# A change to a kernel

A Trainium2 kernel in raw Bass. Each change is traced through the code before it is run; then its result is given, and at the end why.

## The inputs

From the reference program:

~~~python
kernel_name = 'mk_gnn_resnorm_d2_gnn_r8_1f0eac'
~~~

The reference program's inputs, by name, type and shape:

~~~text
x: float32 [6250, 256]
src: int32 [206250]
dst: int32 [206250]
L0_gnn_Wq: float32 [256, 256]
L0_gnn_Wk: float32 [256, 256]
L0_gnn_Wv: float32 [256, 256]
L0_gnn_O_w: float32 [256, 256]
L0_gnn_O_b: float32 [256]
L0_gnn_ln1_w: float32 [256]
L0_gnn_ln1_b: float32 [256]
L0_gnn_f1_w: float32 [256, 512]
L0_gnn_f1_b: float32 [512]
L0_gnn_f2_w: float32 [512, 256]
L0_gnn_f2_b: float32 [256]
L0_gnn_ln2_w: float32 [256]
L0_gnn_ln2_b: float32 [256]
L0_gnn_gru_w_ih: float32 [256, 768]
L0_gnn_gru_w_hh: float32 [256, 768]
L0_gnn_gru_b_ih: float32 [768]
L0_gnn_gru_b_hh: float32 [768]
L1_gnn_W: float32 [256, 256]
L1_gnn_a: float32 [512]
~~~

## The kernel

This version passes the check below. Parts that the changes do not touch are left out, as marked.

~~~python
from contextlib import ExitStack, contextmanager
import numpy as np
import concourse.bass as bass
from concourse import mybir
F32 = mybir.dt.float32
F32R = mybir.dt.float32r
BF16 = mybir.dt.bfloat16
F16 = mybir.dt.float16
I32 = mybir.dt.int32
ALU = mybir.AluOpType
ACT = mybir.ActivationFunctionType
AX = mybir.AxisListType
P = 128
N_NODES = 6250
N_EDGES = 206250
D = 256
KC = D // P
N_HEADS = 8
D_HEAD = D // N_HEADS
D_FFN = 2 * D
FC = D_FFN // P
TILES = -(-N_NODES // P)
GROUP = 7
GROUPS = TILES // GROUP
HALF = GROUP * P // 2
ROWS = TILES * P
TRASH = ROWS
EROW = 16
SLOTS = 1
EDGE_TILES = -(-(N_EDGES + SLOTS * P) // (EROW * P)) * EROW
EDGES = EDGE_TILES * P
HT = D + 2
EPS = 1e-5
# ... lines 34 to 40 stand in the diff
assert TILES == GROUPS * GROUP and GROUPS % 2 == 1
def before(g, n, slots):
    return GROUP * g + max(0, n - slots + 1)
def upto(g, n):
    return GROUP * g + n + 1
def tile_rows(g, n):
    return bass.ds(g * (GROUP * P) + n * P, P)
class Kit:
# ... lines 49 to 51 left out
    def sb(self, name, shape, dt=F32):
        return self.ctx.enter_context(self.nc.sbuf_tensor(name, shape, dt))
    def ps(self, name, shape, dt=F32):
        return self.ctx.enter_context(self.nc.psum_tensor(name, shape, dt))
    def sem(self, name):
        self.sems.append(self.ctx.enter_context(self.nc.semaphore(name)))
        return self.sems[-1]
# ... lines 59 to 61 left out
    def stage(self, last=False):
        with ExitStack() as ctx:
# ... lines 64 to 67 left out
            with self.nc.Block() as block:
                @block.gpsimd
                def _(pool):
                    numbers = sorted(sem.num for sem in kit.sems)
                    first = numbers[0]
                    for n, following in zip(numbers, numbers[1:] + [None]):
                        if following != n + 1:
                            pool.sem_clear(range(first, n + 1))
# ... lines 76 to 88 stand in the diff
    return c
def split_rows(ap):
    return ap.rearrange("(k p) n -> p k n", p=P)
class UpdateWeights:
    FIRST_WORDS = KC * D + 4 * D + 4 * KC + KC * D_FFN + FC
    def __init__(self, nc, kit, tmp, w):
        def sb(name, shape):
            return tmp.enter_context(nc.sbuf_tensor(name, shape, F32))
        self.w = w
        self.wo, self.rows, self.norms = sb("wo", [P, KC, D]), sb("rows", [P, 4, D]), sb("norms", [P, 2, 2, KC])
        self.f1, self.f1_b = sb("f1", [P, KC, D_FFN]), sb("f1_bias", [P, FC])
        self.f2, self.gru, self.w1 = sb("f2", [P, FC, D]), sb("gru", [P, KC, 4 * D]), sb("w1", [P, KC, HT])
# ... lines 101 to 106 stand in the diff
    def load_first(self, nc, sp):
        sp.dma_start(self.wo[:], split_rows(self.w["O_w"])).then_inc(self.first_in, 16)
        for j, name in enumerate(("O_b", "ln1_w", "ln1_b", "f2_b")):
            sp.dma_start(self.rows[:, j, :], self.w[name].partition_broadcast(P)).then_inc(self.first_in, 16)
        for j, name in enumerate(("ln1_w", "ln1_b", "ln2_w", "ln2_b")):
            with nc.allow_non_contiguous_dma("a few hundred norm weights, once"):
                sp.dma_start(self.norms[:, j // 2, j % 2, :], self.w[name].rearrange("(m p) -> p m", p=P)).then_inc(self.first_in, 16)
        sp.dma_start(self.f1[:], split_rows(self.w["f1_w"])).then_inc(self.ffn_in, 16)
        with nc.allow_non_contiguous_dma("a few hundred bias values, once"):
            sp.dma_start(self.f1_b[:], self.w["f1_b"].rearrange("(m p) -> p m", p=P)).then_inc(self.ffn_in, 16)
    def load_rest(self, nc, sp):
        for name, dst in (("f2_w", self.f2[:]), ("gru_w_hh", self.whh), ("L1_W", self.w1[:, :, 0:D]),
# ... lines 119 to 121 left out
        for name, dst in (("gru_b_ih", self.bih), ("gru_b_hh", self.bhh)):
            with nc.allow_non_contiguous_dma("a few hundred bias values, once"):
                sp.dma_start(dst[:], self.w[name].rearrange("(m p) -> p m", p=P)).then_inc(self.rest_in, 16)
    def fold(self, nc, dve):
        dve.wait_ge(self.rest_in, self.REST)
        g = self.gru
# ... lines 128 to 133 stand in the diff
                nc.vector.tensor_tensor(self.junk, self.w1[:, k, 0:D], self.a[:, j * D:(j + 1) * D], ALU.mult).then_inc(self.folded, 1)
                n += 1
                dve.wait_ge(self.folded, n)
                nc.vector.tensor_reduce(self.w1[:, k, D + j:D + j + 1], self.junk, AX.X, ALU.add).then_inc(self.folded, 1)
# ... lines 138 to 142 left out
def tile_steps(eng, step, delay):
    for T in range(PASS):
        step(T, T % QUAD)
    with eng.Fori(1, LAST_TILE // PASS) as i:
# ... lines 147 to 150 left out
def attention_rows(nc, kit, c, w, x, x1_out, dst, pairs, found, chunk, parts):
    with ExitStack() as tmp:
        def sb(name, shape, dt=F32):
            return tmp.enter_context(nc.sbuf_tensor(name, shape, dt))
        def ps(name, shape):
            return tmp.enter_context(nc.psum_tensor(name, shape, F32))
# ... lines 157 to 167 left out
        mx, sm, rs = (sb(s, [P, 2, N_HEADS]) for s in ("score_max", "prob_sum", "prob_rsum"))
# ... lines 169 to 176 left out
        shifted, exped = kit.sem("scores_shifted"), kit.sem("scores_exped")
        summed, inverted, probs = kit.sem("probs_summed"), kit.sem("probs_inverted"), kit.sem("probs_ready")
        av_ready, x1_ready = kit.sem("av_products_ready"), kit.sem("x1_ready")
        x1_summed, weighted = kit.sem("x1_summed"), kit.sem("values_weighted")
        LEFT = N_HEADS - 2
        x1_stored = [kit.sem(f"x1_stored{n}") for n in range(QUAD)]
        high, low = kit.sem("x1_high"), kit.sem("x1_low")
# ... lines 184 to 196 left out
        with nc.Block() as block:
# ... lines 198 to 256 left out
            def _(act):
                def step(T, u):
                    t, s = T - 6, u % 2
                    if is_tile(t):
                        act.wait_ge(less_high, T - 5)
                        nc.scalar.activation(part(1, t), x1_sum[:, s:s + 1, 0:D], ACT.Copy,
                                             scale=X1_SCALE * LOW_SCALE).then_inc(low, 1)
# ... lines 264 to 287 left out
                    if is_tile(t):
# ... lines 289 to 294 left out
                        nc.scalar.activation(part(0, t), x1_sum[:, q % 2:q % 2 + 1, 0:D], ACT.Copy,
                                             scale=X1_SCALE).then_inc(high, 1)
# ... lines 297 to 373 left out
def hold(eng, sem, value, least=1):
    if isinstance(value, int):
        eng.wait_ge(sem, value)
        return
    value = eng.snap(eng.to_reg(value))
    eng.wait_ge(sem, least)
    eng.wait_ge(sem, value)
def group_rows(g):
    return bass.ds(g * (GROUP * P), GROUP * P)
def order(steps):
    out = []
    for step in steps.split():
        name, at = step.split(":")
        shift = 1 if at.endswith("+1") else -1 if at.endswith("-1") else 0
# ... lines 388 to 391 left out
        for name, n, shift in steps:
# ... lines 393 to 421 left out
def update_rows(nc, kit, c, w, x, x1, agg, xmid_out, table_out, over, st_kept, flagged, norm_sems, prefetch):
    with ExitStack() as tmp:
        def sb(name, shape, dt=F32):
            return tmp.enter_context(nc.sbuf_tensor(name, shape, dt))
        def ps(name, shape):
            return tmp.enter_context(nc.psum_tensor(name, shape, F32))
        weights = UpdateWeights(nc, kit, tmp, w)
        at, xb, h1, hb, h2 = (sb(f"u_{s}", [P, GROUP, D]) for s in ("attn", "x_plus_bias", "h1", "h1_plus_bias", "h2"))
        bk, xm = sb("u_gru_rows", [P, GROUP, D]), sb("u_xmid", [P, GROUP, D])
# ... lines 431 to 434 left out
        stats = sb("u_stats", [P, nc.vector.BN_STATS_DIM])
        mv = [sb(f"u_mean_var{w}", [P, GROUP, 2]) for w in range(3)]
        ve, rs = ([sb(f"u_{s}{w}", [P, GROUP]) for w in range(3)] for s in ("var_eps", "rstd"))
        ends, wide = sb("u_st_ends", [P, 3]), sb("u_st_wide", [1, 2])
# ... lines 439 to 442 left out
        tp, mo, hf = ps("u_tp", [P, 2, 512]), ps("u_mo", [P, 2, 512]), ps("u_hf", [P, 4, 512])
        x_in, message_in = kit.sem("u_x_loaded"), kit.sem("u_x1_and_agg_loaded")
        xmid_stored, table_stored = kit.sem("xmid_stored"), kit.sem("table_stored")
# ... lines 446 to 453 left out
        stats_ready, mean_ready = norm_sems["stats"], norm_sems["mean"]
        var_ready, rstd_ready = ([kit.sem(f"u_{s}{w}") for w in range(2)] + [norm_sems[s]] for s in ("var", "rstd"))
# ... lines 456 to 459 left out
        st_ends, st_largest, st_turned = (kit.sem("st_" + s) for s in ("ends", "largest", "turned"))
        REL, GQ = 2 * FC, 2 * KC
# ... lines 462 to 468 left out
        def sync(sp):
# ... lines 470 to 480 left out
            for g in range(GROUPS):
# ... lines 482 to 492 left out
                if g == 1:
                    sp.wait_ge(table_stored, 16 * 2)
                    flag = sp.value_load(c["flag"][0:1, 0:1], min_val=0, max_val=1)
# ... lines 496 to 499 left out
        def tensor(pe):
# ... lines 501 to 534 left out
            for g, what, n in in_order(UPDATE_TENSOR):
# ... lines 536 to 546 left out
                elif what == "f1":
                    half, m = n // FC, n % FC
# ... lines 549 to 552 left out
                elif what == "f2":
                    pe.wait_ge(relued, REL * g + (FC if n < 3 else REL))
                    if (g, n) == (0, 0):
                        pe.wait_ge(weights.rest_in, weights.REST)
# ... lines 557 to 560 left out
                elif what == "gate":
                    q, slot = n // 4, n % 4
                    half, m = q // KC, q % KC
                    pe.wait_ge(evacuated["h2"], upto(g, 3 if half == 0 else GROUP - 1))
                    if (g, n) == (0, 0):
                        pe.wait_ge(weights.folded, weights.FOLDED)
                    half_matmul(g, what, n, weights.gru, slot * D + m * P, h2T, half, gates_summed)
                elif what == "gru":
# ... lines 569 to 572 left out
                    for k in range(KC):
                        last = nc.tensor.transpose(tp[:, use % 2, k * P:(k + 1) * P], nT[:, k, n * P:(n + 1) * P], c["ident"][:])
                    last.then_inc(turned[what], 1)
                elif what == "xmid":
                    pe.wait_ge(xm_ready, upto(g, n))
                    turn(g, what, n, xm)
                else:
# ... lines 580 to 585 stand in the diff
            act.wait_ge(over, 1)
            def copied(g, what, n, dst):
                act.wait_ge(turned[what], upto(g, n))
                nc.scalar.copy(dst, tp[:, TURN_AT[g, what, n] % 2, 0:D].rearrange("p (k c) -> p k c", k=KC)).then_inc(
                    evacuated[what], 1)
            def scaled(g, what, n, dst, norm):
                act.wait_ge(turned[what], upto(g, n))
                for k in range(KC):
                    last = nc.scalar.activation(dst[:, k, n * P:(n + 1) * P], tp[:, TURN_AT[g, what, n] % 2, k * P:(k + 1) * P],
                                                ACT.Identity, bias=weights.norms[:, norm, 1, k:k + 1],
                                                scale=weights.norms[:, norm, 0, k:k + 1])
                last.then_inc(evacuated[what], 1)
            for g, what, n in in_order(UPDATE_SCALAR):
# ... lines 599 to 602 left out
                elif what == "h1":
                    if g:
                        act.wait_ge(f1_summed, REL * (g - 1) + (FC if n < 3 else REL))
                    elif n == 0:
                        act.wait_ge(weights.first_in, weights.FIRST)
                    scaled(g, what, n, h1T, 0)
                elif what == "relu":
                    half, m = n // FC, n % FC
                    act.wait_ge(f1_summed, REL * g + n + 1)
                    if g:
                        act.wait_ge(f2_summed, upto(g - 1, 3 if half == 0 else GROUP - 1))
                    elif n == 0:
                        act.wait_ge(weights.ffn_in, weights.FFN)
                    nc.scalar.activation(gT[:, m, half * HALF:(half + 1) * HALF], hf[:, HALF_AT[g, "f1", n] % 4, 0:HALF], ACT.Relu,
                                         bias=weights.f1_b[:, m:m + 1]).then_inc(relued, 1)
# ... lines 618 to 621 left out
                elif what == "sigmoid":
                    q, slot = n // 2, n % 2
                    half, m = q // KC, q % KC
# ... lines 625 to 629 left out
                    nc.scalar.activation((rT, zT)[slot][:, m, half * HALF:(half + 1) * HALF],
                                         hf[:, HALF_AT[g, "gate", 4 * q + slot] % 4, 0:HALF], ACT.Sigmoid,
                                         bias=weights.brz[:, slot * KC + m:slot * KC + m + 1]).then_inc(gates, 1)
                elif what == "tanh":
                    half, m = n // KC, n % KC
# ... lines 635 to 654 left out
        def gpsimd(pool):
            pool.wait_ge(over, 1)
            def rstd(g, which, n):
                pool.wait_ge(var_ready[which], upto(g, n))
                nc.gpsimd.tensor_tensor(rs[which][:, n:n + 1], ve[which][:, n:n + 1], c["half"][:], ALU.pow).then_inc(
                    rstd_ready[which], 1)
# ... lines 661 to 683 left out
        def vector(dve):
# ... lines 685 to 693 left out
            def normalise(g, which, n, dst, src, ready):
                dve.wait_ge(rstd_ready[which], upto(g, n))
                nc.vector.tensor_scalar(dst, src, mv[which][:, n, 0:1], rs[which][:, n:n + 1], ALU.subtract, ALU.mult).then_inc(ready, 1)
            rows_done = 0
            for g, what, n in in_order(UPDATE_VECTOR):
# ... lines 699 to 724 left out
                elif what == "reset":
                    half, m = n // KC, n % KC
                    cols = slice(half * HALF, (half + 1) * HALF)
# ... lines 728 to 732 left out
                    nc.vector.scalar_tensor_tensor(out=nT[:, m, cols], in0=hf[:, new_hidden, 0:HALF], scalar=weights.bhh[:, 4 + m:5 + m],
                                                   in1=rT[:, m, cols], op0=ALU.add, op1=ALU.mult).then_inc(reset_applied, 1)
                    dve.wait_ge(reset_applied, GQ * g + n + 1)
                    nc.vector.tensor_tensor(nT[:, m, cols], nT[:, m, cols], hf[:, new_in, 0:HALF], ALU.add).then_inc(new_pre, 1)
                elif what == "blend":
                    half, m = n // KC, n % KC
                    cols = slice(half * HALF, (half + 1) * HALF)
                    done = GQ * g + n + 1
                    dve.wait_ge(new_ready, done)
                    dve.wait_ge(gates, 2 * done)
                    nc.vector.tensor_tensor(rT[:, m, cols], h2T[:, m, cols], nT[:, m, cols], ALU.subtract).then_inc(z_applied, 1)
                    dve.wait_ge(z_applied, 2 * done - 1)
                    nc.vector.tensor_tensor(rT[:, m, cols], rT[:, m, cols], zT[:, m, cols], ALU.mult).then_inc(z_applied, 1)
                    dve.wait_ge(z_applied, 2 * done)
                    nc.vector.tensor_tensor(nT[:, m, cols], rT[:, m, cols], nT[:, m, cols], ALU.add).then_inc(o_ready, 1)
# ... lines 748 to 751 left out
                else:
# ... lines 753 to 755 left out
                    normalise(g, 2, n, xm[:, n, :], bk[:, n, :], xm_ready)
            dve.wait_ge(st_kept, GROUPS)
            both = c["st"][:].rearrange("p t k -> p (t k)")
            nc.vector.tensor_reduce(ends[:, 0:1], both, AX.X, ALU.max).then_inc(st_ends, 1)
            nc.vector.tensor_reduce(ends[:, 1:2], both, AX.X, ALU.min).then_inc(st_ends, 1)
            dve.wait_ge(st_ends, 2)
# ... lines 762 to 768 stand in the diff
            nc.vector.tensor_tensor(c["flag"][:], c["flag"][:], wide[:, 1:2], ALU.max).then_inc(flagged, 1)
        return {"sync": sync, "tensor": tensor, "scalar": scalar, "gpsimd": gpsimd, "vector": vector}
class EdgeWalk:
    def __init__(self, kit, tmp, nc, name, weighted, bank, like=None):
        def sb(what, shape, dt=F32):
            return tmp.enter_context(nc.sbuf_tensor(f"{name}_{what}", shape, dt))
        self.weighted, self.cols = weighted, HT if weighted else D
# ... lines 776 to 778 left out
        self.rows, self.old, self.recv = sb("rows", [P, self.cols]), sb("old", [P, self.cols]), sb("recv", [P, HT])
# ... lines 780 to 783 left out
        self.to_f, self.to = sb("to_f", [P, 1]), sb("to", [P, 1], I32)
        self.sums = bank
# ... lines 786 to 849 left out
def edge_walk_pool(nc, pool, k, table, out):
    nc.gpsimd.memset(k.old[:], 0.0).then_inc(k.s_zeroed, 1)
    nc.gpsimd.iota(k.trash[:], [[0, 1]], base=TRASH, channel_multiplier=1,
                   allow_small_or_imprecise_dtypes=True).then_inc(k.s_consts, 1)
    nc.gpsimd.memset(k.below[:], 1.0).then_inc(k.s_below_set, 1)
    pool.wait_ge(k.s_below_set, 1)
    nc.gpsimd.affine_select(out=k.below[:], in_=k.below[:], compare_op=ALU.is_gt, fill=0.0, base=0,
                            pattern=[[-1, P]], channel_multiplier=1).then_inc(k.s_consts, 1)
    pool.wait_ge(k.s_cleared, 16 * ((ROWS + P) // P))
    with pool.Fori(0, EDGE_TILES) as t:
        hold(pool, k.s_idx_in, t * 48 + 48)
        nc.gpsimd.indirect_dma_start(k.rows[:], None, table, bass.IndirectOffsetOnAxis(ap=k.gat[:, 0:1], axis=0)) \
            .then_inc(k.s_rows_in, 16)
        if k.weighted:
            nc.gpsimd.indirect_dma_start(k.recv[:], None, table, bass.IndirectOffsetOnAxis(ap=k.seg[:, 0:1], axis=0)) \
                .then_inc(k.s_recv_in, 16)
        hold(pool, k.s_to_ready, t + 1)
        nc.gpsimd.indirect_dma_start(k.old[:], None, out, bass.IndirectOffsetOnAxis(ap=k.to[:, 0:1], axis=0)) \
            .then_inc(k.s_old_in, 16)
        hold(pool, k.s_added, t + 1)
        nc.gpsimd.indirect_dma_start(out, bass.IndirectOffsetOnAxis(ap=k.to[:, 0:1], axis=0), k.old[:], None) \
            .then_inc(k.s_stored, 16)
        hold(pool, k.s_stored, t * 16 + 16)
# ... lines 873 to 922 left out
CHUNKS = -(-ROWS // (2 * WINDOW * P)) * 2
# ... lines 924 to 944 left out
        self.high = memory.sb("e_high", [P, REACH], I32)
# ... lines 946 to 971 left out
    def sb(name, shape, dt=F32):
        return held.sb(name, shape, dt)
# ... lines 974 to 981 left out
    real, late = held.sb("e_real", [P, CHUNKS]), held.sb("e_late", [P, CHUNKS])
    next_one, wrap = held.sb("e_next_one", [P, P]), held.sb("e_wrap", [P, P])
    ones, bad, verdict = held.sb("e_ones", [P, 1]), held.sb("e_bad", [P, 2]), held.sb("e_verdict", [1, 1])
# ... lines 985 to 990 left out
    split, found_stored, ends_loaded = kit.sem("e_split"), kit.sem("e_found_stored"), kit.sem("e_ends_loaded")
# ... lines 992 to 1082 left out
        nc.vector.tensor_copy(c["flag"][:], verdict[:])
# ... lines 1084 to 1109 left out
def count_and_sum(nc, kit, c, x1_parts, dst, src, x1, agg, counts, pairs, found, chunk, over, prefetch):
    with ExitStack() as tmp:
        def sb(name, shape, dt=F32):
            return tmp.enter_context(nc.sbuf_tensor(name, shape, dt))
# ... lines 1114 to 1118 left out
        sums = sb("b_sums", [P, 2, D])
        pcnt = tmp.enter_context(nc.psum_tensor("b_pcounts", [P, 2, BATCH, STRIDE], F32))
        pagg = tmp.enter_context(nc.psum_tensor("b_pagg", [P, 2, 512], F32))
        walk = EdgeWalk(kit, tmp, nc, "l0", False, pagg[:, 0, :])
        picked, split = kit.sem("b_chunk_picked"), kit.sem("b_chunk_split")
# ... lines 1124 to 1145 left out
        def sync(sp):
            flag = sp.value_load(c["flag"][0:1, 0:1], min_val=0, max_val=1)
# ... lines 1148 to 1182 left out
        def gpsimd(pool):
            flag = pool.value_load(c["flag"][0:1, 0:1], min_val=0, max_val=1)
# ... lines 1185 to 1213 left out
        def vector(dve):
            flag = dve.value_load(c["flag"][0:1, 0:1], min_val=0, max_val=1)
# ... lines 1216 to 1263 left out
        def tensor(pe):
            flag = pe.value_load(c["flag"][0:1, 0:1], min_val=0, max_val=1)
# ... lines 1266 to 1294 left out
        def scalar(act):
            flag = act.value_load(c["flag"][0:1, 0:1], min_val=0, max_val=1)
            with act.If(flag == 0):
                def step(s, k, i, build, use):
                    o = 1 - k
                    for b in range(BATCHES if build else 0):
# ... lines 1301 to 1306 left out
                        nc.scalar.copy(c16[:, k, :, rows].rearrange("p t (j w) -> p t j w", w=WINDOW), counted).then_inc(kept, 1)
                    if use:
                        act.wait_ge(summed, s)
                        act.wait_ge(sums_stored[o], 16 * i)
                        nc.scalar.activation(sums[:, o, :], pagg[:, o, 0:D], ACT.Copy, scale=1.0 / X1_SCALE).then_inc(half_kept, 1)
                steps(act, step)
            with act.Else():
                edge_walk_scalar(nc, act, walk)
# ... lines 1315 to 1340 stand in the diff
        stats_ready, mean_ready, var_ready, rstd_ready = (norm_sems[s] for s in ("stats", "mean", "var", "rstd"))
        NORMS, LAST_NORMS = 3 * TILES, TILES
        spread, s_ready, exp_t = (kit.sem("d_" + s) for s in ("s_spread", "s_ready", "exp_t"))
        sums_in = kit.sem("d_sums_loaded")
        one_set, high_ready, low_ready = (kit.sem("d_" + s) for s in ("one_set", "rows_high", "rows_low"))
        tab_in = [kit.sem(f"d_table_loaded{k}") for k in range(2)]
        per = 512 // P
# ... lines 1348 to 1357 stand in the diff
        def groups(eng, body):
            body(0, False)
# ... lines 1360 to 1372 stand in the diff
        def spread_cols(q):
            return slice(q * per * P, min((q + 1) * per, TILES) * P)
        def load_rows(sp, g):
            sp.dma_start(staged[g % 2][:], table[g * cols:(g + 1) * cols, :].rearrange("(r p) c -> p r c", p=P)) \
                .then_inc(tab_in[g % 2], 16)
        def load_counts(sp, J, t):
            sp.dma_start_transpose(cnt[:, t % GROUP, :].rearrange("p (h l) -> p h l", l=P),
                                   counts[t * P:(t + 1) * P, bass.ds(J * cols, cols)]).then_inc(cnt_in[t % GROUP], 16)
# ... lines 1381 to 1386 left out
        def sync(sp):
            sp.wait_ge(flagged, 1)
            flag = sp.value_load(c["flag"][0:1, 0:1], min_val=0, max_val=1)
            with sp.If(flag == 0):
                def store(J):
                    sp.wait_ge(ready, J * GROUP + GROUP)
                    sp.dma_start(out[bass.ds(J * cols, cols), :].rearrange("(r p) c -> p r c", p=P),
                                 y[:, :, 0:D]).then_inc(stored, 16)
                def body(J, finish):
                    for t in range(TILES):
# ... lines 1397 to 1403 left out
                        if t == TILES - GROUP:
# ... lines 1405 to 1408 left out
                            sp.dma_start(xm[:, :, 0:D], xmid[bass.ds(J * cols, cols), :].rearrange("(r p) c -> p r c", p=P)) \
                                .then_inc(xm_in, 16)
                groups(sp, body)
                for r in range(GROUP):
                    row = ((GROUPS - 1) * GROUP + r) * P
                    sp.wait_ge(ready, (GROUPS - 1) * GROUP + r + 1)
                    sp.dma_start(out[row:row + P, :], y[:, r, 0:D]).then_inc(stored, 16)
                sp.wait_ge(stored, 16 * (GROUPS - 1 + GROUP))
            with sp.Else():
                edge_walk_sync(nc, sp, walk, src, dst, sums)
                sp.wait_ge(walk.s_stored, 16 * EDGE_TILES)
                def rows(J):
                    at = bass.ds(J * cols, cols)
                    sp.dma_start(y[:, :, 0:D + 1], sums[at, 0:D + 1].rearrange("(r p) c -> p r c", p=P)).then_inc(sums_in, 16)
                    sp.dma_start(xm[:, :, 0:D], xmid[at, :].rearrange("(r p) c -> p r c", p=P)).then_inc(xm_in, 16)
                    sp.wait_ge(ready, J * GROUP + GROUP)
                    sp.dma_start(out[at, :].rearrange("(r p) c -> p r c", p=P), y[:, :, 0:D]).then_inc(stored, 16)
                rows(0)
                with sp.Fori(1, GROUPS) as J:
                    sp.wait_ge(stored, 16 * J)
                    rows(J)
                sp.wait_ge(stored, 16 * GROUPS)
        def vector(dve):
            def add_and_stats(J, r, part=0):
                n = J * GROUP + r + 1
                dve.wait_ge(inverted, 2 * J + 2 * part + 2)
                dve.wait_ge(xm_in, 16 * J + 16)
                nc.vector.scalar_tensor_tensor(out=y[:, r, 0:D], in0=y[:, r, 0:D], scalar=rd[:, r:r + 1],
                                               in1=xm[:, r, 0:D], op0=ALU.mult, op1=ALU.add).then_inc(added, 1)
                dve.wait_ge(added, n)
                nc.vector.bn_stats(stats[:], y[:, r, 0:D]).then_inc(stats_ready, 1)
                hold(dve, stats_ready, NORMS + n)
# ... lines 1441 to 1446 stand in the diff
                                        ALU.mult).then_inc(ready, 1)
            dve.wait_ge(flagged, 1)
            flag = dve.value_load(c["flag"][0:1, 0:1], min_val=0, max_val=1)
            with dve.If(flag == 0):
                def set_ones(g):
                    dve.wait_ge(tab_in[g % 2], 16 * (g // 2) + 16)
                    nc.vector.memset(staged[g % 2][:, :, D], 1.0).then_inc(one_set, 1)
                def rows_low(m):
                    dve.wait_ge(high_ready, m + 1)
                    nc.vector.scalar_tensor_tensor(out=low[:, m, :], in0=staged[m // GROUP % 2][:, m % GROUP, :],
                                                   scalar=t_scale[:, m:m + 1], in1=high[:, m, :], op0=ALU.mult,
                                                   op1=ALU.subtract).then_inc(low_ready, 1)
                set_ones(0)
                def invert_last(part, r0, r1):
                    dve.wait_ge(kept, (GROUPS - 1) * GROUP + r1)
                    nc.vector.tensor_scalar(rd[:, r0:r1], y[:, r0:r1, D], TINY, None, ALU.max).then_inc(inverted, 1)
                    dve.wait_ge(inverted, 2 * (GROUPS - 1) + 2 * part + 1)
                    nc.vector.reciprocal(rd[:, r0:r1], rd[:, r0:r1]).then_inc(inverted, 1)
                def invert(J):
                    dve.wait_ge(kept, J * GROUP + GROUP)
                    nc.vector.tensor_scalar(rd[:], y[:, :, D], TINY, None, ALU.max).then_inc(inverted, 1)
                    dve.wait_ge(inverted, 2 * J + 1)
# ... lines 1469 to 1506 stand in the diff
                    for r in range(r0, r1):
                        add_and_stats(GROUPS - 1, r, part)
                        if r >= 1:
                            normalise(GROUPS - 1, r - 1)
                normalise(GROUPS - 1, GROUP - 1)
            with dve.Else():
                edge_walk_vector(nc, dve, walk)
                with dve.Fori(0, GROUPS) as J:
                    dve.wait_ge(sums_in, 16 * J + 16)
                    nc.vector.tensor_scalar(y[:, :, 0:D], y[:, :, 0:D], 0.0, None, ALU.max).then_inc(kept, 1)
                    nc.vector.tensor_scalar(rd[:], y[:, :, D], TINY, None, ALU.max).then_inc(inverted, 1)
                    dve.wait_ge(inverted, 2 * J + 1)
                    nc.vector.reciprocal(rd[:], rd[:]).then_inc(inverted, 1)
                    dve.wait_ge(kept, J + 1)
                    for r in range(GROUP):
                        add_and_stats(J, r)
                    for r in range(GROUP):
                        normalise(J, r)
        def keep_spread(act, q):
# ... lines 1526 to 1536 stand in the diff
            flag = act.value_load(c["flag"][0:1, 0:1], min_val=0, max_val=1)
            with act.If(flag == 0):
                def round_rows(m):
                    act.wait_ge(one_set, m // GROUP + 1)
                    act.wait_ge(exp_t, 2)
                    nc.scalar.activation(high[:, m, :], staged[m // GROUP % 2][:, m % GROUP, :], ACT.Copy,
                                         scale=t_scale[:, m:m + 1]).then_inc(high_ready, 1)
                for m in range(2):
                    round_rows(m)
                def keep(J):
                    act.wait_ge(stored, 16 * J)
                    for r in range(GROUP):
                        if r < GROUP - 1:
                            act.wait_ge(done, J * (GROUP - 1) + r + 1)
# ... lines 1551 to 1566 stand in the diff
                            if late_spread(t - 2):
                                keep_spread(act, late_spread(t - 2))
                            if t + ROWS_AHEAD < TILES:
                                round_rows(t + ROWS_AHEAD)
                groups(act, body)
                keep(GROUPS - 1)
            with act.Else():
                edge_walk_scalar(nc, act, walk)
# ... lines 1575 to 1590 stand in the diff
            for t in range(q * per, min(TILES, (q + 1) * per)):
                col = t % per * P
                last = nc.tensor.matmul(acc[:, GROUP, col:col + P], c["st"][:, t, 0:1].broadcast_to([P, P]), c["ident"][:],
                                        start=True, stop=True)
            last.then_inc(spread, 1)
        def tensor(pe):
            for q in range(FIRST):
                spread_sources(pe, q)
            pe.wait_ge(flagged, 1)
# ... lines 1600 to 1606 stand in the diff
                def body(J, together=TOGETHER):
                    for t in range(together):
# ... lines 1609 to 1622 stand in the diff
                            if r == GROUP - 1:
                                last.then_inc(used, 1)
                        if r < GROUP - 1:
                            last.then_inc(done, 1)
                body(0)
                with pe.Fori(0, (GROUPS - 3) // 2) as i:
                    for k in range(2):
                        body(2 * i + 1 + k)
                body(GROUPS - 2)
                body(GROUPS - 1, LAST_TOGETHER)
            with pe.Else():
                edge_walk_tensor(nc, pe, walk)
# ... lines 1635 to 1637 left out
def build(nc, a, out):
# ... lines 1639 to 1643 left out
    table = scratch("node_table", [ROWS, HT])
    agg, sums = scratch("agg", [ROWS + P, D]), scratch("sums", [ROWS + P, HT])
# ... lines 1646 to 1648 left out
        kit = Kit(nc, ctx)
# ... lines 1650 to 1659 left out
                norm_sems = {s: k.sem(f"rows_{s}") for s in ("stats", "mean", "var", "rstd")}
# ... lines 1661 to 1713 left out
~~~

## The check

Each version is built for the chip and then run in the instruction-level simulator with its race detector on. The run must end, and the outputs must be finite and agree with the reference within bounds. A version can fail by a data race, a semaphore race, a deadlock, NaN or inf, wrong values, a read of memory that it has not written, or a refusal by the build. The simulator fills memory that was never written with NaN and refuses most reads of bytes that still belong to an earlier tile.

## Change 1, to the kernel above

~~~diff
--- before.py
+++ after.py
@@ -34,7 +34,10 @@
 SCORE_SCALE = float(D_HEAD) ** -0.5
 ALPHA = 0.2
 TINY = 1.2e-38
-SPAN = 40.0
+SPAN = 4.0
+W_NORM = 2.0
+WEIGHT_SCALE = 16.0
+ROW_SCALE = 32.0
 X1_SCALE = 256.0
 LOW_SCALE = 2048.0
 V_LIMIT = 128.0
@@ -76,13 +79,17 @@
                             first = following
 def lasting(nc, kit):
     c = {"ident": kit.sb("ident", [P, P]), "half": kit.sb("minus_half", [P, 1]), "flag": kit.sb("edges_irregular", [1, 1], I32),
-         "st": kit.sb("s_and_t", [P, TILES, 2])}
+         "st": kit.sb("s_and_t", [P, TILES, 2]), "ones": kit.sb("ones_column", [P, 1]),
+         "scales": kit.sb("log_scales", [P, 2])}
     zeroed = kit.sem("ident_zeroed")
     with nc.Block() as block:
         @block.gpsimd
         def _(pool):
             nc.gpsimd.memset(c["ident"][:], 0.0).then_inc(zeroed, 1)
             nc.gpsimd.memset(c["half"][:], -0.5)
+            nc.gpsimd.memset(c["ones"][:], 1.0)
+            nc.gpsimd.memset(c["scales"][:, 0:1], float(np.log(WEIGHT_SCALE)))
+            nc.gpsimd.memset(c["scales"][:, 1:2], float(np.log(ROW_SCALE)))
             pool.wait_ge(zeroed, 1)
             nc.gpsimd.affine_select(out=c["ident"][:], in_=c["ident"][:], compare_op=ALU.not_equal, fill=1.0,
                                     base=0, pattern=[[-1, P]], channel_multiplier=1)
@@ -101,6 +108,7 @@
         self.bih, self.bhh, self.brz = sb("bih", [P, 6]), sb("bhh", [P, 6]), sb("brz", [P, 4])
         self.first_in, self.ffn_in = kit.sem("first_weights_in"), kit.sem("ffn_weights_in")
         self.rest_in, self.folded = kit.sem("rest_weights_in"), kit.sem("weights_folded")
+        self.squares, self.squared = sb("w1_squares", [P, D]), kit.sem("w1_squared")
         self.FIRST, self.FFN, self.REST, self.FOLDED = 16 * 9, 16 * 2, 16 * 7, 3 + 4 * KC
     def until_gates(self, whh, a, junk):
         self.whh, self.a, self.junk = whh, a, junk
@@ -128,6 +136,14 @@
         nc.vector.tensor_copy(g[:, :, 3 * D:4 * D], self.whh[:, :, 2 * D:3 * D]).then_inc(self.folded, 1)
         nc.vector.tensor_tensor(g[:, :, 0:2 * D], g[:, :, 0:2 * D], self.whh[:, :, 0:2 * D], ALU.add).then_inc(self.folded, 1)
         nc.vector.tensor_tensor(self.brz[:], self.bih[:, 0:4], self.bhh[:, 0:4], ALU.add).then_inc(self.folded, 1)
+        scale = SPAN / W_NORM ** 2
+        nc.vector.scalar_tensor_tensor(out=self.squares[:], in0=self.w1[:, 0, 0:D], scalar=scale, in1=self.w1[:, 0, 0:D],
+                                       op0=ALU.mult, op1=ALU.mult).then_inc(self.squared, 1)
+        nc.vector.scalar_tensor_tensor(out=self.junk, in0=self.w1[:, 1, 0:D], scalar=scale, in1=self.w1[:, 1, 0:D],
+                                       op0=ALU.mult, op1=ALU.mult).then_inc(self.squared, 1)
+        dve.wait_ge(self.squared, 2)
+        nc.vector.tensor_tensor(self.squares[:], self.squares[:], self.junk, ALU.add).then_inc(self.squared, 1)
+        dve.wait_ge(self.squared, 3)
         n = 3
         for k in range(KC):
             for j in range(2):
@@ -580,6 +596,8 @@
                     pe.wait_ge(evacuated["xmid"], upto(g, n))
                     rows_matmul(g, what, n, xmT, weights.w1, KC, HT, table_summed)
             pe.wait_ge(evacuated["xmid"], upto(GROUPS - 1, GROUP - 1))
+            pe.wait_ge(weights.squared, 3)
+            nc.tensor.matmul(tp[0:1, 0, P:P + D], c["ones"][:], weights.squares[:], start=True, stop=True)
             pe.wait_ge(st_largest, 1)
             nc.tensor.matmul(tp[0:1, 0, 0:P], ends[:, 2:3], c["ident"][:], start=True, stop=True).then_inc(st_turned, 1)
         def scalar(act):
@@ -762,7 +780,7 @@
             nc.vector.scalar_tensor_tensor(out=ends[:, 2:3], in0=ends[:, 1:2], scalar=-1.0, in1=ends[:, 0:1], op0=ALU.mult,
                                            op1=ALU.max).then_inc(st_largest, 1)
             dve.wait_ge(st_turned, 1)
-            nc.vector.tensor_reduce(wide[:, 0:1], tp[0:1, 0, 0:P], AX.X, ALU.max).then_inc(st_ends, 1)
+            nc.vector.tensor_reduce(wide[:, 0:1], tp[0:1, 0, 0:P + D], AX.X, ALU.max).then_inc(st_ends, 1)
             dve.wait_ge(st_ends, 3)
             nc.vector.tensor_scalar(wide[:, 1:2], wide[:, 0:1], SPAN, None, ALU.is_gt).then_inc(st_ends, 1)
             dve.wait_ge(st_ends, 4)
@@ -1315,26 +1333,30 @@
         return {"sync": sync, "tensor": tensor, "scalar": scalar, "gpsimd": gpsimd, "vector": vector, "walk": walk}
 def weigh_and_sum(nc, kit, c, src, dst, table, counts, sums, xmid, out, st_kept, flagged, norm_sems, first_walk, prefetch):
     cols = GROUP * P
-    slots = 4
+    slots = 5
+    units = [(0,)] + [(t, t + 1) for t in range(1, TILES, 2)]
+    UNITS = len(units)
+    assert TILES % 2 == 1 and UNITS % slots == 0
     with ExitStack() as tmp:
         def sb(name, shape, dt=F32):
             return tmp.enter_context(nc.sbuf_tensor(name, shape, dt))
-        high, low = sb("d_rows_high", [P, TILES, HT], F32R), sb("d_rows_low", [P, TILES, HT], F32R)
+        high, low = sb("d_rows_high", [P, TILES, HT], F16), sb("d_rows_low", [P, TILES, HT], F16)
         s_exp = sb("d_s_exp", [P, TILES * P])
         t_cap, t_scale = sb("d_t_cap", [P, TILES]), sb("d_t_scale", [P, TILES])
-        wgt, wh, wl = sb("d_weights", [P, slots, cols]), sb("d_weights_high", [P, slots, cols], F32R), \
-            sb("d_weights_low", [P, slots, cols], F32R)
-        rd, rs = sb("d_rweights", [P, GROUP]), sb("d_rstd", [P, GROUP])
+        wgt, wh, wl = sb("d_weights", [P, slots, 2, cols]), sb("d_weights_high", [P, slots, 2, cols], F16), \
+            sb("d_weights_low", [P, slots, 2, cols], F16)
+        rd, rs, shift = sb("d_rweights", [P, GROUP]), sb("d_rstd", [P, GROUP]), sb("d_shift", [P, GROUP])
         stats, mv, ve = sb("d_stats", [P, nc.vector.BN_STATS_DIM]), sb("d_mv", [P, GROUP, 2]), sb("d_var_eps", [P, GROUP])
         acc = tmp.enter_context(nc.psum_tensor("d_acc", [P, GROUP + 1, 512], F32))
         walk = EdgeWalk(kit, tmp, nc, "l1", True, acc[:, 0, :], like=first_walk)
-        sb("d_beyond_update", [P, P])
+        sb("d_beyond_update", [P, 5900])
         xm, y = sb("d_xmid", [P, GROUP, HT]), sb("d_y", [P, GROUP, HT])
         cnt = sb("d_counts", [P, GROUP, cols], F16)
         staged = (y, xm)
         weighted, rounded, split, used = kit.sem("d_weighted"), kit.sem("d_rounded"), kit.sem("d_split"), kit.sem("d_used")
         done = kit.sem("d_done")
         kept = kit.sem("d_kept")
+        divided, negated, shifted = kit.sem("d_divided"), kit.sem("d_mean_negated"), kit.sem("d_shifted")
         cnt_in = [kit.sem(f"d_counts_loaded{n}") for n in range(GROUP)]
         inverted, xm_in, stored = (kit.sem("d_" + s) for s in ("clamped_then_inverted", "xmid_loaded", "out_stored"))
         added, ready = kit.sem("d_added"), kit.sem("d_ready")
@@ -1348,10 +1370,7 @@
         spreads = -(-TILES // per)
         FIRST = -(-GROUP // per)
         ROWS_AHEAD = 4
-        KEEP = 1
-        FINISH = 4
-        APART = 4
-        THREES = 20
+        KEEP, INVERT, STATS, NORMAL, PER_UNIT = 1, 2, 4, 13, 2
         TOGETHER = TILES - 2
         LAST_TOGETHER = TILES - 4
         LAST_PARTS = ((0, 1), (1, 3), (3, 6), (6, GROUP))
@@ -1360,13 +1379,21 @@
             with eng.Fori(0, (GROUPS - 1) // 2) as i:
                 for k in range(2):
                     body(2 * i + 1 + k, True)
-        def free_block(eng, sem, J, t):
-            before_t = [u for u in range(t) if slot(u) == slot(t)]
-            back = t - before_t[-1] if before_t else t + TILES - max(u for u in range(TILES) if slot(u) == slot(t))
-            if before_t or J * TILES > 0 or not isinstance(J, int):
-                eng.wait_ge(sem, J * TILES + t + 1 - back)
-        def slot(t):
-            return t % 4 if t < THREES else (t - THREES) % 3 if t < THREES + 9 else (t - THREES - 9) % 4
+        def in_unit(t):
+            return (t + 1) // 2, (t + 1) % 2
+        def weights_of(which, t):
+            u, k = in_unit(t)
+            return which[:, u % slots, k]
+        def unit_of(which, u):
+            return which[:, u % slots] if len(units[u]) == 2 else which[:, u % slots, 1]
+        def free_unit(eng, sem, J, u, per_tile=False):
+            if u >= slots:
+                done = units[u - slots][-1] + 1 if per_tile else u - slots + 1
+                eng.wait_ge(sem, J * (TILES if per_tile else UNITS) + done)
+            elif not isinstance(J, int) or J >= 1:
+                back = u - slots + UNITS
+                done = units[back][-1] + 1 - TILES if per_tile else back + 1 - UNITS
+                eng.wait_ge(sem, J * (TILES if per_tile else UNITS) + done)
         def late_spread(t):
             q = FIRST + t // 2
             return q if t >= 0 and t % 2 == 0 and q < spreads else None
@@ -1441,6 +1468,18 @@
                 nc.vector.bn_aggr(mv[:, r, :], stats[:]).then_inc(mean_ready, 1)
                 dve.wait_ge(mean_ready, NORMS + n)
                 nc.vector.tensor_scalar(ve[:, r:r + 1], mv[:, r, 1:2], EPS, None, ALU.add).then_inc(var_ready, 1)
+            def stats_of(J, r):
+                n = J * GROUP + r + 1
+                dve.wait_ge(added, n)
+                nc.vector.bn_stats(stats[:], y[:, r, 0:D]).then_inc(stats_ready, 1)
+                hold(dve, stats_ready, NORMS + n)
+                nc.vector.bn_aggr(mv[:, r, :], stats[:]).then_inc(mean_ready, 1)
+            def variances(J):
+                dve.wait_ge(mean_ready, NORMS + J * GROUP + GROUP)
+                if not isinstance(J, int) or J >= 1:
+                    dve.wait_ge(ready, J * GROUP)
+                nc.vector.tensor_scalar(shift[:], mv[:, :, 0], -1.0, None, ALU.mult).then_inc(negated, 1)
+                nc.vector.tensor_scalar(ve[:], mv[:, :, 1], EPS, None, ALU.add).then_inc(var_ready, GROUP)
             def normalise(J, r):
                 dve.wait_ge(rstd_ready, LAST_NORMS + J * GROUP + r + 1)
                 nc.vector.tensor_scalar(y[:, r, 0:D], y[:, r, 0:D], mv[:, r, 0:1], rs[:, r:r + 1], ALU.subtract,
@@ -1469,38 +1508,39 @@
                     nc.vector.reciprocal(rd[:], rd[:]).then_inc(inverted, 1)
                 def weigh(J, t):
                     dve.wait_ge(cnt_in[t % GROUP], J * (GROUPS * 16) + (t // GROUP) * 16 + 16)
-                    free_block(dve, split, J, t)
-                    nc.vector.scalar_tensor_tensor(out=wgt[:, slot(t), :], in0=s_exp[:, bass.ds(J * cols, cols)],
+                    if t in (u[0] for u in units):
+                        free_unit(dve, split, J, in_unit(t)[0])
+                    nc.vector.scalar_tensor_tensor(out=weights_of(wgt, t), in0=s_exp[:, bass.ds(J * cols, cols)],
                                                    scalar=t_cap[:, t:t + 1], in1=cnt[:, t % GROUP, :], op0=ALU.min,
                                                    op1=ALU.mult).then_inc(weighted, 1)
-                def weights_low(J, t):
-                    dve.wait_ge(rounded, J * TILES + t + 1)
-                    free_block(dve, used, J, t)
-                    nc.vector.tensor_tensor(wl[:, slot(t), :], wgt[:, slot(t), :], wh[:, slot(t), :],
-                                            ALU.subtract).then_inc(split, 1)
+                def weights_low(J, u):
+                    dve.wait_ge(rounded, J * UNITS + u + 1)
+                    free_unit(dve, used, J, u, per_tile=True)
+                    nc.vector.tensor_tensor(unit_of(wl, u), unit_of(wgt, u), unit_of(wh, u), ALU.subtract).then_inc(split, 1)
                 def body(J, finish):
                     dve.wait_ge(s_ready, spreads if finish else FIRST)
-                    for t in range(TILES):
-                        if finish and t == FINISH:
+                    for u, tiles in enumerate(units):
+                        if finish and u == INVERT:
                             invert(J - 1)
-                        weigh(J, t)
-                        if not finish and t == 0:
-                            for m in range(ROWS_AHEAD - 1):
-                                rows_low(m)
-                            weights_low(J, 0)
-                        if t >= (1 if finish else 2):
-                            weights_low(J, t - 1)
-                        if not finish:
-                            if t + ROWS_AHEAD < TILES and (t + ROWS_AHEAD) % GROUP == 0:
-                                set_ones((t + ROWS_AHEAD) // GROUP)
-                            if t + ROWS_AHEAD - 1 < TILES:
-                                rows_low(t + ROWS_AHEAD - 1)
-                        r, late = divmod(t - FINISH - 2, APART)
-                        if finish and late == 0 and 0 <= r < GROUP:
-                            add_and_stats(J - 1, r)
-                        if finish and late == 2 and 0 <= r < GROUP:
-                            normalise(J - 1, r)
-                    weights_low(J, TILES - 1)
+                        for t in tiles:
+                            weigh(J, t)
+                            if not finish and t == 0:
+                                for m in range(ROWS_AHEAD - 1):
+                                    rows_low(m)
+                            if not finish:
+                                if t + ROWS_AHEAD < TILES and (t + ROWS_AHEAD) % GROUP == 0:
+                                    set_ones((t + ROWS_AHEAD) // GROUP)
+                                if t + ROWS_AHEAD - 1 < TILES:
+                                    rows_low(t + ROWS_AHEAD - 1)
+                            if not finish and t == 0:
+                                weights_low(J, 0)
+                        if u >= (1 if finish else 2):
+                            weights_low(J, u - 1)
+                        if finish and STATS <= u < STATS + GROUP:
+                            stats_of(J - 1, u - STATS)
+                        if finish and u == STATS + GROUP:
+                            variances(J - 1)
+                    weights_low(J, UNITS - 1)
                 groups(dve, body)
                 for part, (r0, r1) in enumerate(LAST_PARTS):
                     invert_last(part, r0, r1)
@@ -1526,11 +1566,11 @@
             act.wait_ge(spread, q + 1)
             at = spread_cols(q)
             nc.scalar.activation(s_exp[:, at], acc[:, GROUP, 0:at.stop - at.start], ACT.Exp,
-                                 scale=-(1.0 - ALPHA)).then_inc(s_ready, 1)
+                                 bias=c["scales"][:, 0:1], scale=-(1.0 - ALPHA)).then_inc(s_ready, 1)
         def scalar(act):
             act.wait_ge(st_kept, GROUPS)
-            nc.scalar.activation(t_cap[:], c["st"][:, :, 1], ACT.Exp, scale=1.0 - ALPHA).then_inc(exp_t, 1)
-            nc.scalar.activation(t_scale[:], c["st"][:, :, 1], ACT.Exp, scale=-1.0).then_inc(exp_t, 1)
+            nc.scalar.activation(t_cap[:], c["st"][:, :, 1], ACT.Exp, bias=c["scales"][:, 0:1], scale=1.0 - ALPHA).then_inc(exp_t, 1)
+            nc.scalar.activation(t_scale[:], c["st"][:, :, 1], ACT.Exp, bias=c["scales"][:, 1:2], scale=-1.0).then_inc(exp_t, 1)
             for q in range(FIRST):
                 keep_spread(act, q)
             act.wait_ge(flagged, 1)
@@ -1551,16 +1591,26 @@
                         else:
                             act.wait_ge(used, J * TILES + TILES)
                         nc.scalar.activation(y[:, r, :], acc[:, r, 0:HT], ACT.Relu).then_inc(kept, 1)
-                def round_high(J, t):
-                    act.wait_ge(weighted, J * TILES + t + 1)
-                    free_block(act, used, J, t)
-                    nc.scalar.copy(wh[:, slot(t), :], wgt[:, slot(t), :]).then_inc(rounded, 1)
+                def round_high(J, u):
+                    act.wait_ge(weighted, J * TILES + units[u][-1] + 1)
+                    free_unit(act, used, J, u, per_tile=True)
+                    nc.scalar.copy(unit_of(wh, u), unit_of(wgt, u)).then_inc(rounded, 1)
+                def normal(J, r):
+                    if r == 0:
+                        act.wait_ge(shifted, J + 1)
+                    nc.scalar.activation(y[:, r, 0:D], y[:, r, 0:D], ACT.Identity, bias=shift[:, r:r + 1],
+                                         scale=rs[:, r:r + 1]).then_inc(ready, 1)
                 def body(J, finish):
-                    for t in range(TILES):
-                        round_high(J, t)
-                        if finish and t == KEEP:
+                    for u, tiles in enumerate(units):
+                        round_high(J, u)
+                        if finish and u == KEEP:
                             keep(J - 1)
-                        if not finish:
+                        if finish:
+                            for r in range(PER_UNIT * (u - NORMAL), PER_UNIT * (u - NORMAL + 1)):
+                                if 0 <= r < GROUP:
+                                    normal(J - 1, r)
+                            continue
+                        for t in tiles:
                             if t == 0:
                                 for m in range(2, ROWS_AHEAD):
                                     round_rows(m)
@@ -1575,16 +1625,31 @@
         def gpsimd(pool):
             pool.wait_ge(flagged, 1)
             flag = pool.value_load(c["flag"][0:1, 0:1], min_val=0, max_val=1)
-            def rstds():
+            def rstd(J, r):
+                pool.wait_ge(var_ready, LAST_NORMS + J * GROUP + r + 1)
+                nc.gpsimd.tensor_tensor(rs[:, r:r + 1], ve[:, r:r + 1], c["half"][:], ALU.pow).then_inc(rstd_ready, 1)
+            with pool.If(flag == 0):
+                with pool.Fori(0, GROUPS - 1) as J:
+                    pool.wait_ge(inverted, 2 * J + 2)
+                    pool.wait_ge(xm_in, 16 * J + 16)
+                    for r in range(GROUP):
+                        nc.gpsimd.tensor_tensor(y[:, r, 0:D], y[:, r, 0:D], rd[:, r:r + 1].broadcast_to([P, D]),
+                                                ALU.mult).then_inc(divided, 1)
+                    for r in range(GROUP):
+                        pool.wait_ge(divided, J * GROUP + r + 1)
+                        nc.gpsimd.tensor_tensor(y[:, r, 0:D], y[:, r, 0:D], xm[:, r, 0:D], ALU.add).then_inc(added, 1)
+                    pool.wait_ge(var_ready, LAST_NORMS + J * GROUP + GROUP)
+                    nc.gpsimd.tensor_tensor(rs[:], ve[:], c["half"][:].broadcast_to([P, GROUP]), ALU.pow).then_inc(rstd_ready, GROUP)
+                    pool.wait_ge(rstd_ready, LAST_NORMS + J * GROUP + GROUP)
+                    pool.wait_ge(negated, J + 1)
+                    nc.gpsimd.tensor_tensor(shift[:], shift[:], rs[:], ALU.mult).then_inc(shifted, 1)
+                for r in range(GROUP):
+                    rstd(GROUPS - 1, r)
+            with pool.Else():
+                edge_walk_pool(nc, pool, walk, table, sums)
                 with pool.Fori(0, GROUPS) as J:
                     for r in range(GROUP):
-                        pool.wait_ge(var_ready, LAST_NORMS + J * GROUP + r + 1)
-                        nc.gpsimd.tensor_tensor(rs[:, r:r + 1], ve[:, r:r + 1], c["half"][:], ALU.pow).then_inc(rstd_ready, 1)
-            with pool.If(flag == 0):
-                rstds()
-            with pool.Else():
-                edge_walk_pool(nc, pool, walk, table, sums)
-                rstds()
+                        rstd(J, r)
         def spread_sources(pe, q):
             if q >= 1:
                 pe.wait_ge(s_ready, q)
@@ -1600,7 +1665,7 @@
             flag = pe.value_load(c["flag"][0:1, 0:1], min_val=0, max_val=1)
             with pe.If(flag == 0):
                 def products(t, r):
-                    a, b = wh[:, slot(t), r * P:(r + 1) * P], wl[:, slot(t), r * P:(r + 1) * P]
+                    a, b = weights_of(wh, t)[:, r * P:(r + 1) * P], weights_of(wl, t)[:, r * P:(r + 1) * P]
                     nc.tensor.matmul(acc[:, r, 0:HT], a, high[:, t, :], start=(t == 0), stop=False)
                     nc.tensor.matmul(acc[:, r, 0:HT], a, low[:, t, :], start=False, stop=False)
                     return nc.tensor.matmul(acc[:, r, 0:HT], b, high[:, t, :], start=False, stop=(t == TILES - 1))
@@ -1609,14 +1674,14 @@
                         if isinstance(J, int) and J == 0 and late_spread(t):
                             spread_sources(pe, late_spread(t))
                         pe.wait_ge(low_ready, t + 1)
-                        pe.wait_ge(split, J * TILES + t + 1)
+                        pe.wait_ge(split, J * UNITS + in_unit(t)[0] + 1)
                         for r in range(GROUP):
                             if t == 0 and (not isinstance(J, int) or J >= 1):
                                 pe.wait_ge(kept, J * GROUP + r + 1 - GROUP)
                             last = products(t, r)
                         last.then_inc(used, 1)
                     pe.wait_ge(low_ready, TILES)
-                    pe.wait_ge(split, J * TILES + TILES)
+                    pe.wait_ge(split, J * UNITS + UNITS)
                     for r in range(GROUP):
                         for t in range(together, TILES):
                             last = products(t, r)
~~~

### Trace

1. Hunks in order.
   - Constants: SPAN 40 → 4, plus W_NORM, WEIGHT_SCALE, ROW_SCALE.
   - `lasting`: `ones`, `scales`.
   - UpdateWeights: `squares`, semaphore `squared`.
   - `fold`: column squares through `junk`.
   - Tensor tail: a matmul into `tp[0:1, 0, P:P + D]`. Vector tail: the reduce widens to P+D.
   - `weigh_and_sum`: fp16 `high`, `low`, `wh`, `wl`; five slots of two tiles; `shift`; a pad of 5900 words; three semaphores; `free_unit`.
   - `stats_of` and `variances` are new, and the vector and scalar loops go by unit.

2. Constants and `fold`. The two squares write `squares` and `junk`, `wait_ge(self.squared, 2)` precedes the add, and `wait_ge(self.squared, 3)` precedes the next write of `junk`. `w1` is loaded under `rest_in`, awaited at the top of `fold`. That last wait protects only a read of `junk` by an earlier VectorE instruction.

3. Tensor tail. The ones matmul gives 256 column sums in bank 0, columns 128 to 383. The next matmul has start=True over columns 0 to 127. By the Trainium skill's PSUM page this clears bits, not data, so the sums survive. Matmuls complete in program order, so `st_turned` covers both. The operands come from the ended `lasting` block and from `squared` 3. Closed.

4. Space. Old `d_` buffers up to the pad, without the five small ones that stay as they are: 101136 + 25088 + 392 + 43008 + 512 = 170136 bytes. New: 50568 + 25088 + 392 + 71680 + 28 + 23600 = 171356. The growth of 1220 bytes exceeds the 1024 of `w1_squares`, so `xm`, `y`, `cnt` keep their distance beyond the update. The walk's full size is left out, so no exact total can be formed.

5. Units. TILES = 49, so there are 25 units, and 25 % 5 = 0. Tile 0 maps to (0, 1), tile 1 to (1, 0), tile 2 to (1, 1), tile 48 to (24, 1). `unit_of` for unit 0 takes half 1, which agrees. For u = 5, `split` must reach 25J + 1; per tile, `used` must reach 49J + 1. For u = 0 and J ≥ 1, back = 20: `split` 25J − 4 and `used` 49J − 8, exactly unit 20 (tiles 39, 40) of the previous trip. For u = 24, `used` 49J + 39 is tile 38. The tensor tail starts at tile 47 (unit 24), or 45 (unit 23) on the last trip. Counts agree.

6. Does the first trip deadlock? At u = 1 the vector side runs `rows_low(4)`, needing `high_ready` 5, which the scalar side gives in unit 0. `rows_low(5)` needs `round_rows(5)`, after `round_high(0, 1)`, which needs `weighted` 3, already given by `weigh(0, 2)`. At u = 2, `rows_low(7)` needs `round_rows(7)`, before the scalar's `keep_spread(3)`. That spread is issued by the tensor side at tile 2, after `split` 2, which `weights_low(0, 1)` supplies without it. No cycle.

7. Does a finishing trip deadlock? `KEEP` is 1 and `INVERT` is 2. The scalar reaches `keep` after `weighted` 49J + 3. The vector side does `weigh(J, 2)` in unit 1, before its invert in unit 2. `variances` falls at u = 11, the scalar's `normal` at u = 13 to 16, before the store that SP makes at tile 42. Closed.

8. Pool chain. The multiply waits for `inverted` 2J + 2 and `xm_in`. The add waits for `divided` row by row. The power waits for `var_ready`, and the shift product for `rstd_ready` and `negated`. `variances(J)` waits for `ready` 7J before rewriting `shift` and `ve`, which covers the scalar's reads and, through them, Pool's. `ready` and `added` change engine only for the last group, after `kept` has ordered the earlier increments. One instruction adds 7 to `var_ready`; the Trainium skill's overview speaks of compute increments by 1, and no printed line shows a refusal.

9. Values. The weight per count is at most 16·exp(3.2) ≈ 392. A row is at most 32·exp(4)·16·2 ≈ 55900, taking a normalised row norm of 16, below 65504. The scales appear in numerator and denominator alike and cancel. High plus low fp16 keeps about 22 bits. Inputs outside the bounds go to the edge walk, which does not use the scales.

10. The single `stats` buffer. In `add_and_stats` the sequence is `bn_stats`, hold, `bn_aggr`, then `dve.wait_ge(mean_ready, NORMS + n)`. `stats_of` ends at `bn_aggr(...).then_inc(mean_ready, 1)` with no wait after it. Next unit, `bn_stats(stats[:])` writes the bytes that `bn_aggr` reads. Does another wait cover this? Take J = 0, r = 0, at u = 4 of trip 1. Its `bn_aggr` raises `mean_ready` to 148. At u = 5 the waits are `cnt_in`; `split` for unit 0; `rounded` for unit 4, raised from `weighted` of tile 8, which precedes that `bn_aggr`; `used` of earlier tiles; and `added` 2, raised by Pool independently. None follows from `mean_ready` 148. The first wait on it is in `variances` at u = 11, after seven rewrites.

11. Is VectorE's own order enough? The Trainium skill's VectorE page calls the DRAIN a start-to-start gap and not a visibility fence; it measures read-after-write and does not settle write-after-read. The kernel's own habit points one way. `weigh` waits for `split`, though VectorE had already met `rounded` for the slot, so that wait guards only its own earlier read. The `squared` 3 wait is of the same sort. The pair on `stats` is the only reuse found without such a wait. Three other VectorE instructions stand between, so real data would very likely be right.

12. `mv` rewritten by the next trip's `bn_aggr` is ordered through `added`, since Pool has by then met `var_ready` and `negated`. `y` rewritten by `keep` is ordered through `stored`.

13. Weighing: slots, counts, ranges and cross-engine chains all close. The one opening is the write of `stats` by `bn_stats` against the preceding `bn_aggr` read, with no semaphore between. The forecast is a reported data race there, held with moderate confidence because in-order execution on one engine may be accepted as ordering.

Verdict before the run: it fails with a data race (chance of passing: 48 in 100).

### Result

The version failed with a data race.

~~~text
RaceCondition: Single-core race (core 0)
WRITE(d_t_cap) without proper synchronization with prior op READ(u_xmid) that updates xmid_stored to 112, but this WRITE only waited on xmid_stored >= 96. The prior op is SDMA packets on HWDGE queue of SP (qSPDynamicHW) engines 0,1,2,3,4,5,6,7,8,9,10,11,12,13,14,15 (#262 on engine 0).
Prior Instruction I-2254 :  SP DMACopy wait:S[xmid_ready]>=49 out=[dt.float32@xmid_set+1376256:[[256, 128], [32768, 7], [1, 256]]] in=[dt.float32@u_xmid_set:[[1792, 128], [256, 7], [1, 256]]] queue=qSPDynamicHW mode=Copy oob_is_err=True cce_op=AluOpType.bypass single_packet=False ant_dge_precooked=True  update:S[xmid_stored]+=16
Current Instruction I-13786 : ACT Activation wait:S[s_and_t_kept]>=7 out=[dt.float32@d_t_cap_set:[[49, 128], [1, 49]]] in=[dt.float32@s_and_t_set+1:[[98, 128], [2, 49]], dt.float32@log_scales_set:[[2, 128], [1, 1]], 0.8, 0] func=ActivationFunctionType.Exp  update:S[d_exp_t]++1
~~~

## Trying a fix

The message sets ScalarE's write of `d_t_cap` (I-13786) against SP's last `u_xmid` store (I-2254), which raises `xmid_stored` to 112. The write inherited only 96. With `high` and `low` in F16, `t_cap` starts at 50568 + 25088 = 75656 bytes, formerly 126224. Update weights take 25728 bytes, five row buffers 35840 and `bk` 7168, so, with a common base, `xm` spans 68736 to 75904: an overlap. `st_kept` does not cover that store. `t_scale` and `wgt` now also lie lower, likely over buffers the table store reads. The pad cannot restore the old distance, so ScalarE must wait for both stores before `t_cap`; `s_ready` carries that to VectorE. Step 10's reuse of `stats` is likewise an overwrite without a wait, and gets one.

~~~diff
--- before.py
+++ after.py
@@ -460,4 +460,5 @@
         x_in, message_in = kit.sem("u_x_loaded"), kit.sem("u_x1_and_agg_loaded")
         xmid_stored, table_stored = kit.sem("xmid_stored"), kit.sem("table_stored")
+        c["row_stores"] = (xmid_stored, table_stored)
         turned = {s: kit.sem(f"u_{s}_turned") for s in ("attn", "h1", "h2", "gru", "xmid")}
         evacuated = {s: kit.sem(f"u_{s}_evacuated") for s in ("attn", "h1", "h2", "gru", "xmid")}
@@ -1475,4 +1476,5 @@
                 hold(dve, stats_ready, NORMS + n)
                 nc.vector.bn_aggr(mv[:, r, :], stats[:]).then_inc(mean_ready, 1)
+                dve.wait_ge(mean_ready, NORMS + n)
             def variances(J):
                 dve.wait_ge(mean_ready, NORMS + J * GROUP + GROUP)
@@ -1570,4 +1572,6 @@
         def scalar(act):
             act.wait_ge(st_kept, GROUPS)
+            for row_store in c["row_stores"]:
+                act.wait_ge(row_store, 16 * GROUPS)
             nc.scalar.activation(t_cap[:], c["st"][:, :, 1], ACT.Exp, bias=c["scales"][:, 0:1], scale=1.0 - ALPHA).then_inc(exp_t, 1)
             nc.scalar.activation(t_scale[:], c["st"][:, :, 1], ACT.Exp, bias=c["scales"][:, 1:2], scale=-1.0).then_inc(exp_t, 1)
~~~

The wait for 112 on `xmid_stored` orders the last read of `u_xmid` before `t_cap`, `t_scale` and, through `s_ready`, the weights. Neither store depends on ScalarE's later work, so no cycle is expected. The count 112 for `table_stored` is likely, seven group stores, but its lines are left out. The buffers keep their sizes. The remaining risk is another overlap moved by the smaller `high` and `low`, or a fault hidden in the new Pool chain. Chance of passing: 66 in 100.

The patched version passed the check.

The run confirms that the race is gone and `16 * GROUPS` causes no deadlock; it was not run on a chip. The `xmid_stored` wait cures the fault but keeps the overlap. The `table_stored` wait guesses at left-out lines and may add needless order. Nothing tested the `stats` wait alone. "so ScalarE must wait" is too strong: moving the pad before `t_cap` puts it at 75656 + 23600 = 99256, beyond `xm`. That placement was not run, and update buffers in left-out lines may lie there.

## Why change 1 failed

The deciding rule comes from the message: a compute write over bytes a DMA reads must be ordered after that DMA has completed, here `xmid_stored` at its full count of 112. The Trainium skill's DMA page likewise makes only the full completion count proof. Before the change, placement protected these lines: `t_cap` lay at 126224, beyond `xm`, so `act.wait_ge(st_kept, GROUPS)` was enough; at 75656 it falls inside `xm`. `low` covers `xm` in the old layout; there its protection is likely the table loads, in left-out lines. A chip could store corrupted `xmid` rows; not run.

The trace in hindsight. The outcome was reached by a wrong cause: steps 10 and 11 blamed `stats`. Step 4 came nearest. Its totals (170136, 171356, growth 1220) recount correctly for the buffers listed, but it checked only `xm`, `y`, `cnt` and not the buffers before the pad.

Step 10, "after seven rewrites": `bn_stats` runs at u = 4 to 10, so six rewrites follow the first.

Step 13, "The one opening is the write of `stats`": `t_cap` was another, and it is the one reported.

Whether the `stats` reuse would itself have been reported stays open: the first run stopped elsewhere, and the patched version adds a `mean_ready` wait at the end of `stats_of`. Steps 2, 4 and 7 touched left-out lines.

To carry over. When a dtype or size change shifts buffers in memory reused from an earlier stage, recompute the offset of each buffer written early and compare it with the earlier stage's DMA sources, checking that the writer is ordered after their full count, by its own wait or through another engine's.
